# One-hot transpose of the later batches moved from TensorE and PSUM to a DMA transpose on the ACT queue, with a new token-tile order and a separate count pass

A Trainium2 kernel in raw Bass, reviewed for correctness before it was run.

## The reference

~~~python
import numpy as np
import jax
import jax.numpy as jnp
def _softmax(x, axis=-1):
    return jax.nn.softmax(x, axis=axis)
def _gelu(x):
    return jax.nn.gelu(x, approximate=True)
def _silu(x):
    return jax.nn.silu(x)
def _sigmoid(x):
    return jax.nn.sigmoid(x)
def _layernorm(x, axis=-1, eps=1e-05):
    m = jnp.mean(x, axis=axis, keepdims=True)
    v = jnp.var(x, axis=axis, keepdims=True)
    return (x - m) / jnp.sqrt(v + eps)
def _scatter_add(tgt, idx, src, axis=0):
    return tgt.at[idx].add(src)
def _segment_sum(src, seg, n):
    return jax.ops.segment_sum(src, seg, n)
kernel_name = 'mk_conv_seq_d1_conv_nchw1024_r2_447b41'
def setup_inputs(seed: int=0):
    np.random.seed(seed)
    _w = jnp.asarray
    def _rec_inputs():
        import jax
        import jax.numpy as jnp
        _gk = jax.random.key(seed)
        x = -4.65e-05 + 0.9999 * jax.random.normal(jax.random.fold_in(_gk, 1), (8, 512, 32, 48), jnp.float32)
        return x
    x = _rec_inputs()
    def _L0_conv_setup():
        import jax, jax.numpy as jnp
        import numpy as np
        EPS = 1e-12
        key = jax.random.key(seed)
        k1, k2, k3, k4 = jax.random.split(key, 4)
        B, C, H, W_sp = (8, 512, 32, 48)
        N = 40
        x = jax.random.normal(k1, (B, C, H, W_sp), dtype=jnp.float32)
        centroids = jax.random.normal(k2, (N, C), dtype=jnp.float32)
        W = jax.random.normal(k3, (C, C), dtype=jnp.float32) * 0.02
        b = jax.random.normal(k4, (C,), dtype=jnp.float32) * 0.02
        return {'x': x, 'centroids': centroids, 'W': W, 'b': b}
    _L0_conv_all = _L0_conv_setup()
    _L0_conv_in = {k: v for k, v in _L0_conv_all.items() if k in ('centroids', 'W', 'b')}
    del _L0_conv_all
    return {'x': x, 'L0_conv_centroids': _L0_conv_in['centroids'], 'L0_conv_W': _L0_conv_in['W'], 'L0_conv_b': _L0_conv_in['b']}
def reference(x, L0_conv_centroids, L0_conv_W, L0_conv_b):
    import jax
    import jax.numpy as jnp
    def _L0_conv_ref(x, centroids, W, b):
        import jax, jax.numpy as jnp
        import numpy as np
        EPS = 1e-12
        N = centroids.shape[0]
        B = x.shape[0]
        xn = x / jnp.maximum(jnp.linalg.norm(x, axis=1, keepdims=True), EPS)
        cn = centroids / jnp.maximum(jnp.linalg.norm(centroids, axis=1, keepdims=True), EPS)
        sim = jnp.einsum('bchw,nc->bnhw', xn, cn)
        idx = jnp.argmax(sim, axis=1)
        onehot = jax.nn.one_hot(idx, N, dtype=x.dtype)
        sum_x = jnp.einsum('bhwn,bchw->bnc', onehot, x)
        count = jnp.sum(onehot, axis=(1, 2))
        centroids_local = sum_x / jnp.maximum(count, 1.0)[..., None]
        gathered = centroids_local[jnp.arange(B)[:, None, None], idx]
        delta = jnp.transpose(gathered, (0, 3, 1, 2)) - x
        alpha = jnp.exp(-jnp.mean(delta * delta, axis=1, keepdims=True))
        y = x + alpha * delta
        out = jnp.einsum('oc,bchw->bohw', W, y) + b[None, :, None, None]
        return jax.nn.relu(out)
    def _gn(v, G=32, eps=1e-05):
        B_, C_, H_, W_ = v.shape
        g = v.reshape(B_, G, C_ // G, H_, W_)
        m = jnp.mean(g, axis=(2, 3, 4), keepdims=True)
        s = jnp.var(g, axis=(2, 3, 4), keepdims=True)
        return ((g - m) / jnp.sqrt(s + eps)).reshape(v.shape)
    def _ln_c(v, eps=1e-06):
        m = jnp.mean(v, axis=1, keepdims=True)
        s = jnp.var(v, axis=1, keepdims=True)
        return (v - m) / jnp.sqrt(s + eps)
    def _ln_t(v, eps=1e-05):
        m = jnp.mean(v, axis=-1, keepdims=True)
        s = jnp.var(v, axis=-1, keepdims=True)
        return (v - m) / jnp.sqrt(s + eps)
    def _to_tokens(v):
        B_, C_, H_, W_ = v.shape
        return v.reshape(B_, C_, H_ * W_).transpose(0, 2, 1)
    def _from_tokens(t, like):
        B_, C_, H_, W_ = like.shape
        return t.transpose(0, 2, 1).reshape(B_, C_, H_, W_)
    x = _L0_conv_ref(x, L0_conv_centroids, L0_conv_W, L0_conv_b)
    return x
_drawn_inputs = setup_inputs
def setup_inputs(seed=0):
    import zlib
    import numpy as np
    out = dict(_drawn_inputs(seed))
    spreads = {}
    factors = {}
    for name, (base, spread) in spreads.items():
        noise = np.random.default_rng([zlib.crc32(name.encode()), seed]).standard_normal(out[name].shape)
        drawn = base * np.exp(spread * noise) if base else spread * noise
        out[name] = jnp.asarray(drawn.astype(out[name].dtype))
    for name, factor in factors.items():
        out[name] = (out[name] * factor).astype(out[name].dtype)
    return out
~~~

## The kernel before

This version passed the check below.

Parts that the change does not touch are left out, as marked.

~~~python
from contextlib import ExitStack
import numpy as np
import concourse.bass as bass
from concourse import mybir
F32 = mybir.dt.float32
F32R = mybir.dt.float32r
BF16 = mybir.dt.bfloat16
ALU = mybir.AluOpType
ACT = mybir.ActivationFunctionType
AXIS_X = mybir.AxisListType.X
P = 128
BATCH, C, HW, N = 8, 512, 32 * 48, 40
KC = C // P
UNIT = 512
PARTS = HW // UNIT
UNITS = BATCH * PARTS
TILES = UNIT // P
Q = 4
QT = UNIT // Q
BLK = 32
NPAD = 64
HALF = TILES // 2
COPIES = 3
USED = COPIES * N
NK = P
LAG = 2
LOW = P // 2
EPS = 1e-12
TAIL = UNITS - 1 - PARTS
SPLIT = 2
DIRECT = 2
def wait(eng, sem, value):
    if value > 0:
        eng.wait_ge(sem, value)
def y_on_vector(g, h):
    return g == 0 or (g >= TAIL and h == 1)
# ... lines 37 to 49 left out
def build(nc, x, cent, w, bias, out):
    ctx = ExitStack()
    with ctx:
        def sb(name, shape, dt):
            return ctx.enter_context(nc.sbuf_tensor(name, shape, dt))
        def ps(name, shape):
            return ctx.enter_context(nc.psum_tensor(name, shape, F32))
        def sem(name):
            return ctx.enter_context(nc.semaphore(name))
        X = [sb(f"x{j}", [P, KC, HW], F32) for j in range(2)]
        XS = [sb(f"xs{j}", [P, C // BLK, QT], F32) for j in range(2)]
        XT = sb("xt", [P, PARTS, TILES, C], F32)
        XR = sb("xr", [P, SPLIT, TILES, C], F32)
        Z = [sb(f"z{j}", [P, KC, UNIT], F32) for j in range(2)]
        SQ = sb("sq", [P, 2, UNIT], F32)
        upper_sum = sb("upper_sum", [LOW, UNIT], F32)
        SHL = sb("shl", [P, UNIT], F32R)
        YH = [sb(f"yh{j}", [P, KC, UNIT], F32R) for j in range(2)]
        YL = [sb(f"yl{j}", [P, KC, UNIT], F32R) for j in range(2)]
        WH = sb("wh", [P, KC, C], F32R)
        WL = sb("wl", [P, KC, C], F32R)
        OUT = [sb(f"o{j}", [P, KC, UNIT], F32) for j in range(2)]
# ... lines 72 to 78 left out
        G = sb("g", [NK, C], BF16)
# ... lines 80 to 89 left out
        ones = sb("ones", [P, P], F32R)
        select = sb("select", [P, NK], F32R)
        weight = sb("weight", [P, N], BF16)
        cstat = sb("cstat", [P, 7], F32)
        Wraw = OUT[0]
        select0 = OUT[1][:, 0, 0:NK]
        select_rows = select0[:, 0:USED].rearrange("p (r n) -> p r n", r=COPIES)
        craw, csq = SQ[:, 0, :], SQ[:, 1, :]
        column_tiles = (slice(0, N), slice(NPAD, NPAD + N))
        main, gat, fa = ps("main", [P, 2, UNIT]), ps("gat", [P, 2, UNIT]), ps("fa", [P, 2, UNIT])
        al, sumP = ps("al", [P, UNIT]), ps("sump", [P, UNIT])
        simP = [fa[:, 0, 0:256], fa[:, 1, 0:256], fa[:, 0, 256:512]]
        simT = fa[:, :, :].rearrange("p a (s h n) -> p (a s h) n", h=2, n=NPAD)[:, 0:PARTS * TILES, 0:N]
        first = fa[:, 1, 384:384 + PARTS * TILES]
        ohP = fa[:, :, :].rearrange("p a n -> p (a n)").bitcast(BF16)
        def mean(b):
            return al[0:NK, :] if b == 0 else fa[0:NK, 0, :]
        def alpha(g):
            return gat[:, 0, :] if g == 1 else al[:, :]
        x_in = [[sem(f"x_in{j}_{u}") for u in range(PARTS)] for j in range(2)]
        xs_in = [sem(f"xs_in{j}") for j in range(2)]
        w_in, b_in = sem("w_in"), sem("b_in")
        c_in = [sem(f"c_in{j}") for j in range(2)]
        out_done = [sem(f"out_done{j}") for j in range(2)]
        warm_done = sem("warm_done")
        const_done, ident_done = sem("const_done"), sem("ident_done")
        cT_ps, cT_done, norm_step = sem("ct_ps"), sem("ct_done"), sem("norm_step")
        wT_ps, wh_done, wl_done = sem("wt_ps"), sem("wh_done"), sem("wl_done")
        xp_done, xe_dve, xe_act = sem("xp_done"), sem("xe_dve"), sem("xe_act")
        sims_done, simS_done, simT_done = sem("sims_done"), sem("sims_kept"), sem("simt_done")
        arg_step, oh_done, oh3_done = sem("arg_step"), sem("oh_done"), sem("oh3_done")
        ohP_done, ohT_done = sem("ohp_done"), sem("oht_done")
        tr_done, c_done, cop_done = sem("tr_done"), sem("c_done"), sem("cop_done")
        sumsH_done, sumsL_done = sem("sumsh_done"), sem("sumsl_done")
        rc_step, mean_step, rest_step, g_ready = sem("rc_step"), sem("mean_step"), sem("rest_step"), sem("g_ready")
        gat_done, z_done, sq_done = sem("gat_done"), sem("z_done"), sem("sq_done")
        pair_done, s_done, sh_done, sl_done = sem("pair_done"), sem("s_done"), sem("sh_done"), sem("sl_done")
        rest1_done, rest2_done = sem("rest1_done"), sem("rest2_done")
        upper_done, fold_done = sem("upper_done"), sem("fold_done")
        one_done, exp_done, za_done = sem("one_done"), sem("exp_done"), sem("za_done")
        y_pool, y_dve, hi_done = sem("y_pool"), sem("y_dve"), sem("hi_done")
        lo_pool, lo_dve = sem("lo_pool"), sem("lo_dve")
        main_done, relu_done = sem("main_done"), sem("relu_done")
        x_rows = x.rearrange("b (k p) s -> b p k s", p=P)
        x_blocks = x.rearrange("b (m j) s -> b j m s", j=BLK)
        out_rows = out.rearrange("b (k p) s -> b p k s", p=P)
        block = ctx.enter_context(nc.Block())
        def wT(k):
            return (gat[:, 0, :], gat[:, 1, :], main[:, 0, :], main[:, 1, :])[k]
        def span(g):
            return slice(g % PARTS * UNIT, (g % PARTS + 1) * UNIT)
        def pair(h):
            return slice(2 * h, 2 * h + 2)
        def banks(g, h):
            return main if g < DIRECT and h == 1 else gat
        def squares(g, h):
            if g < DIRECT:
                return OUT[g][:, pair(h), :]
            return SQ[:, :, :] if h == 0 else gat[:, :, :]
        def halfword(words, which):
            return words.rearrange("p t c -> p (t c)").bitcast(BF16).rearrange("p (c w) -> p c w", w=2)[:, :, which]
        def plain(b):
            return b == 0
        def wait_y(eng, g, h):
            by_vector, by_pool = made(y_on_vector, g, h)
            if y_on_vector(g, h):
                eng.wait_ge(y_dve, by_vector)
            else:
                eng.wait_ge(y_pool, by_pool)
        def wait_low(eng, g, h):
            by_vector, by_pool = made(low_on_vector, g, h)
            if low_on_vector(g, h):
                eng.wait_ge(lo_dve, by_vector)
            else:
                eng.wait_ge(lo_pool, by_pool)
        @block.sync
        def _(sp):
            def load_x(g):
                b, u = divmod(g, PARTS)
                if b >= 2:
                    for h in range(2):
                        wait_y(sp, g - 2 * PARTS, h)
                sp.dma_start(X[b % 2][:, :, span(g)], x_rows[b, :, :, span(g)]).then_inc(x_in[b % 2][u], 16)
            def load_xs(g):
                wait(sp, tr_done, g - 2 - 2)
                for q in range(Q):
                    at = g % PARTS * UNIT + q * QT
                    sp.dma_start(XS[g % 2][q * BLK:(q + 1) * BLK, :, :], x_blocks[g // PARTS, :, :, at:at + QT]
                                 ).then_inc(xs_in[g % 2], 16)
            def store(g):
                sp.wait_ge(relu_done, KC * (g + 1))
                sp.dma_start(out_rows[g // PARTS, :, :, span(g)], OUT[g % 2][:, :, :]).then_inc(out_done[g % 2], 16)
            sp.dma_start(craw[column_tiles[0], :], cent).then_inc(c_in[0], 16)
            load_x(0)
# ... lines 184 to 216 left out
        def _(pool):
# ... lines 218 to 231 left out
            pool.affine_select(out=select_rows, in_=select_rows, compare_op=ALU.not_equal, fill=1.0,
                               base=-NPAD, pattern=[[0, COPIES], [-1, N]], channel_multiplier=1
                               ).then_inc(ident_done, 1)
            pool.tensor_copy(identb[:, :], ident[:, :]).then_inc(const_done, 1)
            pool.wait_ge(ident_done, 7)
            pool.tensor_copy(select[:, :], select0).then_inc(const_done, 1)
            def y_half(g, h):
# ... lines 239 to 241 left out
                z = Z[g % 2][:, pair(h), :]
                pool.tensor_tensor(z, z, X[g // PARTS % 2][:, pair(h), span(g)], ALU.add).then_inc(y_pool, 1)
            def low_half(g, h):
                if low_on_vector(g, h):
                    return
                pool.wait_ge(hi_done, 2 * g + h + 1)
                wait(pool, main_done, KC * (g - 1))
                pool.tensor_tensor(YL[g % 2][:, pair(h), :], Z[g % 2][:, pair(h), :],
                                   YH[g % 2][:, pair(h), :].bitcast(F32), ALU.subtract).then_inc(lo_pool, 1)
# ... lines 251 to 264 left out
        def _(dve):
            v_ = nc.vector
            def keep_transposed():
                dve.wait_ge(xp_done, 1)
                v_.tensor_copy(XT[:, 0, 0:HALF, :], gat[:, :, :]).then_inc(xe_dve, 1)
            def transpose_half(g, h):
                M = C // BLK
                blocks = slice(h * M // 2, (h + 1) * M // 2)
                if h == 0:
                    dve.wait_ge(xs_in[g % 2], 16 * Q * ((g - PARTS) // 2 + 1))
                    dve.wait_ge(c_done, g - PARTS + 1 if g < 3 * PARTS else g // PARTS * PARTS)
                last = v_.transpose(XT[:, g % PARTS, :, :].rearrange("p t (m j) -> p m t j", j=BLK)[:, blocks, :, :],
                                    XS[g % 2][:, blocks, :])
                if h == 1:
                    last.then_inc(tr_done, 1)
            def second_rest(g):
                dve.wait_ge(rest1_done, splits(g))
# ... lines 282 to 284 left out
            def best_sims(b):
                dve.wait_ge(simT_done, b + 1)
                wait(dve, oh_done, b)
                v_.tensor_reduce(best[:, :], simT, AXIS_X, ALU.max).then_inc(arg_step, 1)
            def first_best(b):
# ... lines 290 to 298 left out
                dve.wait_ge(arg_step, 4 * b + 4)
                wait(dve, c_done, PARTS * b)
                wait(dve, oh3_done, b)
                v_.tensor_tensor(oh[:, :, 0:N], rank[:, :, :], first.unsqueeze(2).to_broadcast(shape), ALU.is_equal
                                 ).then_inc(oh_done, 1)
            def counts(b):
                dve.wait_ge(ohT_done, b + 1)
                wait(dve, g_ready, b)
                v_.tensor_scalar(count1[:, :], count[:, :], 1.0, None, ALU.max).then_inc(rc_step, 1)
                dve.wait_ge(rc_step, 2 * b + 1)
                v_.reciprocal(rcount[:, :], count1[:, :]).then_inc(rc_step, 1)
            def low_clusters(b):
                dve.wait_ge(sumsH_done, b + 1)
                wait(dve, cop_done, b)
                v_.tensor_tensor(sumsL[:, :], sumP[:, :], sumsH[:, :].bitcast(F32), ALU.subtract
                                 ).then_inc(sumsL_done, 1)
# ... lines 315 to 320 left out
            def parts_of_mean(b):
                dve.wait_ge(rest_step, 2 * b + 2)
                wait(dve, gat_done, 2 * PARTS * b)
                v_.scalar_tensor_tensor(out=G[:, :], in0=part[:, :], scalar=below3[:, :], in1=mean(b),
                                        op0=ALU.mult, op1=ALU.add).then_inc(g_ready, 1)
            def delta(g, h):
                dve.wait_ge(gat_done, 2 * g + h + 1)
                if g >= 2:
                    wait_low(dve, g - 2, h)
                v_.tensor_tensor(Z[g % 2][:, pair(h), :], banks(g, h)[:, :, :],
                                 X[g // PARTS % 2][:, pair(h), span(g)], ALU.subtract).then_inc(z_done, 1)
            def add_squares(g):
                upper = squares(g, 1)
# ... lines 334 to 336 left out
                dve.wait_ge(pair_done, 2 * folded(g))
                wait(dve, za_done, 2 * g)
                v_.tensor_tensor(al[:, :], SQ[:, 0, :], upper[:, 1, :], ALU.add).then_inc(s_done, 1)
            def fold(g):
# ... lines 341 to 351 left out
            def y_half(g, h):
# ... lines 353 to 355 left out
                z = Z[g % 2][:, pair(h), :]
                v_.tensor_tensor(z, z, X[g // PARTS % 2][:, pair(h), span(g)], ALU.add).then_inc(y_dve, 1)
            def low_half(g, h):
                if not low_on_vector(g, h):
                    return
                dve.wait_ge(hi_done, 2 * g + h + 1)
                wait(dve, main_done, KC * (g - 1))
                v_.tensor_tensor(YL[g % 2][:, pair(h), :], Z[g % 2][:, pair(h), :],
                                 YH[g % 2][:, pair(h), :].bitcast(F32), ALU.subtract).then_inc(lo_dve, 1)
# ... lines 365 to 369 left out
            v_.memset(oh[:, :, :], 0.0).then_inc(const_done, 1)
            v_.memset(oh3[:, :, USED:NK], 0.0).then_inc(const_done, 1)
            for n in range(N):
                last = v_.memset(weight[:, n:n + 1], float(NPAD - n))
            last.then_inc(const_done, 1)
            dve.wait_ge(norm_step, 4)
            s = lambda c: cstat[:, c:c + 1]
# ... lines 377 to 466 left out
        def _(act):
            a_ = nc.scalar
            def keep_transposed(u, half):
                act.wait_ge(xp_done, 2 * u + half + 1)
                a_.activation(XT[:, u, HALF * half:HALF * (half + 1), :], (gat, main)[half][:, :, :],
                              ACT.Copy).then_inc(xe_act, 1)
            def square(g, h):
                act.wait_ge(z_done, 2 * g + h + 1)
# ... lines 475 to 477 left out
                elif h == 0:
                    wait(act, s_done, folded(g - 1))
                a_.activation(squares(g, h), Z[g % 2][:, pair(h), :], ACT.Square).then_inc(sq_done, 1)
            def move_upper(g):
                act.wait_ge(s_done, folded(g))
                a_.activation(upper_sum[:, :], al[LOW:P, :], ACT.Copy).then_inc(upper_done, 1)
            def high_sum(g):
                act.wait_ge(fold_done, folded(g))
                wait(act, one_done, g)
                a_.activation(SHL[0:LOW, :], al[0:LOW, :], ACT.Copy).then_inc(sh_done, 1)
            def exp(g):
                act.wait_ge(one_done, g + 1)
                a_.activation(alpha(g), alpha(g), ACT.Exp, scale=-1.0 / C).then_inc(exp_done, 1)
            def high_half(g, h):
                wait_y(act, g, h)
                wait(act, main_done, KC * (g - 1))
                a_.activation(YH[g % 2][:, pair(h), :], Z[g % 2][:, pair(h), :], ACT.Copy).then_inc(hi_done, 1)
            def relu(g, o):
                if g < 0:
                    return
                act.wait_ge(main_done, KC * g + o + 1)
                if o == 0:
                    wait(act, out_done[g % 2], 16 * (g // 2))
                a_.activation(OUT[g % 2][:, o, :], main[:, o % 2, :], ACT.Relu, bias=bcol[:, o:o + 1]
                              ).then_inc(relu_done, 1)
            def copy_sims(g):
                b, u = divmod(g, PARTS)
                act.wait_ge(sims_done, g + 1)
                wait(act, simT_done, b)
                dst, src = simS[:, u, :, :].rearrange("p t s -> p (t s)"), simP[u]
                if not plain(b):
                    dst = simS[:, u, :, :].rearrange("p t (q i) -> p q t i", q=Q)
                    src = simP[u].rearrange("p (q t i) -> p q t i", q=Q, t=HALF)
                a_.activation(dst, src, ACT.Copy, scale=cstat[:, 6:7]).then_inc(simS_done, 1)
            def copy_onehot(b):
                act.wait_ge(oh_done, b + 1)
                wait(act, ohP_done, b)
                a_.activation(oh3[:, :, 0:USED].rearrange("p s (r n) -> p s r n", r=COPIES), oh[:, :, 0:N].unsqueeze(2).to_broadcast(
                    [P, PARTS * TILES, COPIES, N]), ACT.Copy).then_inc(oh3_done, 1)
            def evacuate_onehot(b):
                act.wait_ge(ohP_done, b + 1)
                wait(act, g_ready, b)
                wait(act, gat_done, 2 * PARTS * (b - 1))
                a_.activation(ohT[b % 2][:, :], ohP[0:NK, 0:HW], ACT.Copy, accum_out=count[:, :]
                              ).then_inc(ohT_done, 1)
            def copy_sums(b):
                act.wait_ge(c_done, PARTS * (b + 1))
                wait(act, cop_done, b)
                a_.activation(sumsH[:, :], sumP[:, :], ACT.Copy).then_inc(sumsH_done, 1)
            def scale_means(b):
                act.wait_ge(rc_step, 2 * b + 2)
                act.wait_ge(cop_done, b + 1)
                a_.activation(mean(b), mean(b), ACT.Copy, scale=rcount[:, :]).then_inc(mean_step, 1)
            def high_means(b):
                act.wait_ge(mean_step, 2 * b + 1)
                wait(act, g_ready, b)
                a_.activation(part[:, :], mean(b), ACT.Copy).then_inc(mean_step, 1)
            act.wait_ge(norm_step, 1)
            act.wait_ge(cT_ps, 1)
            a_.activation(cT[:, :, 0:N], sumP[:, 0:KC * N].rearrange("p (k n) -> p k n", k=KC),
                          ACT.Copy).then_inc(cT_done, 1)
            for rows, loaded in zip(column_tiles, c_in):
                act.wait_ge(loaded, 16)
                a_.activation(csq[rows, :], craw[rows, :], ACT.Square, accum_out=cstat[rows, 0:1]
                              ).then_inc(norm_step, 1)
            act.wait_ge(norm_step, 3)
            a_.activation(cstat[:, 1:2], cstat[:, 0:1], ACT.Sqrt).then_inc(norm_step, 1)
            act.wait_ge(norm_step, 9)
            a_.activation(warm[:, :], cstat[:, 6:7], ACT.Exp).then_inc(warm_done, 1)
            def high_weights(k):
                act.wait_ge(wT_ps, k + 1)
                a_.activation(WH[:, k, :], wT(k), ACT.Copy).then_inc(wh_done, 1)
            copy_sims(0)
            copy_sims(1)
            keep_transposed(0, 1)
            copy_sims(2)
            keep_transposed(1, 0)
            keep_transposed(1, 1)
            keep_transposed(2, 0)
            keep_transposed(2, 1)
            high_weights(0)
            high_weights(1)
            copy_onehot(0)
            copy_sums(0)
            evacuate_onehot(0)
            high_weights(2)
            scale_means(0)
            high_means(0)
            high_weights(3)
            act.wait_ge(b_in, 16)
            copy_sims(3)
            copy_sims(4)
            square(0, 0)
            copy_sims(5)
            square(0, 1)
            square(1, 0)
            square(1, 1)
            exp(0)
            copy_onehot(1)
            exp(1)
            high_half(0, 0)
            high_half(0, 1)
            high_half(1, 0)
            relu(0, 0)
            relu(0, 1)
            square(2, 0)
            copy_sums(1)
            evacuate_onehot(1)
            square(2, 1)
            scale_means(1)
            high_means(1)
            move_upper(2)
            high_half(1, 1)
            relu(0, 2)
            relu(0, 3)
            high_sum(2)
            for g in range(PARTS, UNITS):
                b, p = divmod(g, PARTS)
                beside = b + 1 < BATCH
                if g > PARTS:
                    relu(g - 3, 3)
                    exp(g - 1)
                square(g, 0)
                if beside and p == 2:
                    copy_sums(b + 1)
                    evacuate_onehot(b + 1)
                    high_half(g - 1, 0)
                    square(g, 1)
                    high_half(g - 1, 1)
                    relu(g - 2, 0)
                    scale_means(b + 1)
                    move_upper(g)
                    high_means(b + 1)
                    high_sum(g)
                    relu(g - 2, 1)
                else:
                    relu(g - 2, 0)
                    if g == PARTS:
# ... lines 616 to 620 left out
                    if beside and p == 0:
                        copy_sims(3 * b + 4)
                    if not beside:
                        relu(g - 2, 1)
                    move_upper(g)
                    if not beside:
                        high_sum(g)
                    high_half(g - 1, 1)
                    if beside and p == 0:
                        relu(g - 2, 1)
                    if beside:
                        high_sum(g)
                    if beside and p == 1:
                        relu(g - 2, 1)
                relu(g - 2, 2)
                if beside and p == 1:
                    copy_onehot(b + 1)
            g = UNITS - 1
            relu(g - 2, 3)
            exp(g)
            relu(g - 1, 0)
            high_half(g, 0)
            relu(g - 1, 1)
            high_half(g, 1)
            relu(g - 1, 2)
            relu(g - 1, 3)
            for o in range(KC):
                relu(g, o)
        @block.tensor
        def _(pe):
            t_ = nc.tensor
            def similarities(g):
                b, u = divmod(g, PARTS)
                pe.wait_ge(x_in[b % 2][u], 16 * (b // 2 + 1))
                if b == 1:
                    pe.wait_ge(ohT_done, 1)
                wait(pe, g_ready, b if b > 1 else 0)
                if u == 2:
                    pe.wait_ge(simS_done, PARTS * b + 1)
                rows = X[b % 2]
                for k in range(KC):
                    for h in range(2):
                        toks = rows[:, k, span(g)]
                        if plain(b):
                            toks = toks[:, h * HALF * P:(h + 1) * HALF * P]
                        else:
                            toks = toks.rearrange("p (q s) -> p q s", q=Q)[:, :, h * HALF * BLK:(h + 1) * HALF * BLK]
                        last = t_.matmul(simP[u][NPAD * h:NPAD * (h + 1), :], cT[:, k, :], toks,
                                         start=(k == 0), stop=(k == KC - 1))
                last.then_inc(sims_done, 1)
            def transpose_sims(b):
                pe.wait_ge(simS_done, PARTS * (b + 1))
                for u in range(PARTS):
                    for t in range(HALF):
                        s = u * HALF + t
                        last = t_.transpose(fa[:, s // 4, (s % 4) * P:(s % 4 + 1) * P], simS[:, u, t, :], ident[:, :])
                last.then_inc(simT_done, 1)
            def slot(u, t):
                return (u * HALF + t % HALF) * 2 + t // HALF
            def transpose_onehot(b):
                pe.wait_ge(oh3_done, b + 1)
                for u in range(PARTS):
                    for t in range(TILES):
                        dst = ohP[0:NK, u * UNIT:(u + 1) * UNIT]
                        if plain(b):
                            dst = dst[:, t * P:(t + 1) * P]
                        else:
                            dst = dst.rearrange("n (q t i) -> n q t i", q=Q, t=TILES)[:, :, t, :]
                        last = t_.transpose(dst, oh3[:, slot(u, t), :], identb[:, :])
                last.then_inc(ohP_done, 1)
            def sum_clusters(b, u):
                opens, closes = u == sum_order(b)[0], u == sum_order(b)[-1]
                if opens:
                    pe.wait_ge(oh_done, b + 1)
                    wait(pe, sumsL_done, b)
                if b > 0:
                    pe.wait_ge(tr_done, PARTS * (b - 1) + u + 1)
                else:
                    pe.wait_ge(xe_dve, 1)
                    pe.wait_ge(xe_act, 2 * u + 1)
                x_parts, onehot = (XT[:, u, :, :].rearrange("p t c -> p (t c)"),), oh[:, :, :]
                if split(PARTS * b + u):
                    pe.wait_ge(oh3_done, b + 1)
                    pe.wait_ge(rest2_done, splits(PARTS * b + u))
                    x_parts = (halfword(XT[:, u, :, :], 1), halfword(XR[:, u, :, :], 1), halfword(XR[:, u, :, :], 0))
                    onehot = oh3[:, :, 0:NPAD]
                for t in range(HALF):
                    for i, x_part in enumerate(x_parts):
                        for h in range(2):
                            tile = HALF * h + t
                            last = t_.matmul(sumP[NPAD * h:NPAD * (h + 1), :], onehot[:, slot(u, tile), :],
                                             x_part[:, tile * C:(tile + 1) * C],
                                             start=(opens and t == 0 and i == 0),
                                             stop=(closes and t == HALF - 1 and i == len(x_parts) - 1))
                last.then_inc(c_done, 1)
            def add_halves(b):
                if b > 0:
                    pe.wait_ge(ohT_done, b + 1)
                pe.wait_ge(sumsH_done, b + 1)
                pe.wait_ge(sumsL_done, b + 1)
                rows = select[:, :]
                t_.matmul(mean(b), rows, sumsH[:, :], start=True, stop=False)
                t_.matmul(mean(b), rows, sumsL[:, :], start=False, stop=True).then_inc(cop_done, 1)
            def gather(g, h):
                b = g // PARTS
                pe.wait_ge(g_ready, b + 1)
                pe.wait_ge(ohT_done, b + 1)
                if g == 0:
                    pe.wait_ge(wl_done, KC // 2 * (h + 1))
                elif g < DIRECT:
                    pe.wait_ge(z_done, 2 * (g - 1) + h + 1)
                elif h == 1:
                    pe.wait_ge(z_done, 2 * g + 1)
                elif g == DIRECT:
                    pe.wait_ge(za_done, 2 * g)
                else:
                    pe.wait_ge(s_done, folded(g - 1))
                for j in range(2):
                    k = 2 * h + j
                    last = t_.matmul(banks(g, h)[:, j, :], G[:, k * P:(k + 1) * P], ohT[b % 2][:, span(g)],
                                     start=True, stop=True)
                last.then_inc(gat_done, 1)
            def sum_squares(g):
                pe.wait_ge(sh_done, folded(g))
                pe.wait_ge(sl_done, folded(g))
                t_.matmul(al[:, :], ones[:, :], SHL[:, :], start=True, stop=True).then_inc(one_done, 1)
            def sum_squares_direct(g):
                for k in range(KC):
                    if k % 2 == 0:
                        pe.wait_ge(sq_done, 2 * g + k // 2 + 1)
                    last = t_.matmul(alpha(g), ones[:, :].bitcast(F32), OUT[g][:, k, :],
                                     start=(k == 0), stop=(k == KC - 1))
                last.then_inc(one_done, 1)
            def convolve(g, o, ks=range(KC)):
                if ks[0] == 0:
                    wait(pe, relu_done, KC * g + o - 1)
                rows = slice(o * P, (o + 1) * P)
                for k in ks:
                    if o == 0 and k % 2 == 0:
                        pe.wait_ge(hi_done, 2 * g + k // 2 + 1)
                        wait_low(pe, g, k // 2)
                    t_.matmul(main[:, o % 2, :], WH[:, k, rows], YH[g % 2][:, k, :], start=(k == 0), stop=False)
                    t_.matmul(main[:, o % 2, :], WH[:, k, rows], YL[g % 2][:, k, :], start=False, stop=False)
                    last = t_.matmul(main[:, o % 2, :], WL[:, k, rows], YH[g % 2][:, k, :], start=False,
                                     stop=(k == KC - 1))
                if ks[-1] == KC - 1:
                    last.then_inc(main_done, 1)
            def transpose_x(u, half):
                if (u, half) == (1, 0):
# ... lines 770 to 772 left out
                for t in range(HALF):
                    at = u * UNIT + (HALF * half + t) * P
                    for k in range(KC):
                        last = t_.transpose((gat, main)[half][:, t, k * P:(k + 1) * P], X[0][:, k, at:at + P],
                                            ident[:, :])
                last.then_inc(xp_done, 1)
            def keep_busy(times):
                for _ in range(times):
# ... lines 781 to 784 left out
            for k in range(KC):
                last = t_.transpose(sumP[:, k * N:(k + 1) * N], craw[0:N, k * P:(k + 1) * P], ident[0:N, 0:N])
            last.then_inc(cT_ps, 1)
            keep_busy(6)
            pe.wait_ge(cT_done, 2)
            def transpose_weights(k):
                pe.wait_ge(w_in, 16)
                pe.wait_ge(xe_act, 4 if k < 2 else 5)
                for o in range(KC):
                    last = t_.transpose(wT(k)[:, o * P:(o + 1) * P], Wraw[:, o, k * P:(k + 1) * P], ident[:, :])
                last.then_inc(wT_ps, 1)
            def high_passes(ks):
                for o in range(2):
                    for k in ks:
                        for weights in (WH, WL):
                            t_.matmul(main[:, o, :], weights[:, k, o * P:(o + 1) * P], YH[0][:, k, :],
                                      start=(k == 0 and weights is WH), stop=False)
            similarities(0)
# ... lines 803 to 805 left out
            similarities(2)
            transpose_x(1, 0)
            transpose_sims(0)
            transpose_x(1, 1)
            transpose_x(2, 0)
            transpose_x(2, 1)
            transpose_weights(0)
            transpose_weights(1)
            pe.wait_ge(const_done, 8)
            sum_clusters(0, 0)
            sum_clusters(0, 1)
            sum_clusters(0, 2)
            transpose_onehot(0)
            transpose_weights(2)
            add_halves(0)
            transpose_weights(3)
            similarities(3)
            similarities(4)
            gather(0, 0)
            gather(0, 1)
            similarities(5)
            gather(1, 0)
            gather(1, 1)
            transpose_sims(1)
            sum_squares_direct(0)
# ... lines 831 to 835 left out
            high_passes(range(2, KC))
            sum_clusters(1, 1)
            wait_low(pe, 0, 0)
            wait_low(pe, 0, 1)
            for o in range(2):
                for k in range(KC):
                    last = t_.matmul(main[:, o, :], WH[:, k, o * P:(o + 1) * P], YL[0][:, k, :],
                                     start=False, stop=(k == KC - 1))
                last.then_inc(main_done, 1)
            gather(2, 0)
            sum_clusters(1, 2)
            gather(2, 1)
            transpose_onehot(1)
            convolve(0, 2, range(0, 2))
            add_halves(1)
            convolve(0, 2, range(2, KC))
            convolve(0, 3)
            for g in range(PARTS, UNITS):
                b, p = divmod(g, PARTS)
                beside = b + 1 < BATCH
                gather(g, 0)
                if beside and p == 2:
                    for u in sum_order(b + 1):
                        sum_clusters(b + 1, u)
                    gather(g, 1)
                    transpose_onehot(b + 1)
                    convolve(g - LAG, 0)
                    add_halves(b + 1)
                else:
                    convolve(g - LAG, 0)
                    if g == PARTS:
                        sum_squares(g - 1)
                    gather(g, 1)
                    if beside and p == 0:
                        similarities(3 * b + 3)
                        similarities(3 * b + 4)
                    if beside and p == 1:
                        similarities(3 * b + 5)
# ... lines 874 to 882 left out
def kernel(x, L0_conv_centroids, L0_conv_W, L0_conv_b):
# ... lines 884 to 888 left out
    arrays = {
        "x": np.ascontiguousarray(x).reshape(BATCH, C, HW),
        "centroids": np.ascontiguousarray(L0_conv_centroids),
        "w": np.ascontiguousarray(L0_conv_W),
        "bias": np.ascontiguousarray(L0_conv_b),
    }
    args = [nc.dram_tensor(n, a.shape, F32, kind="ExternalInput").ap() for n, a in arrays.items()]
    out = nc.dram_tensor("out", (BATCH, C, HW), F32, kind="ExternalOutput").ap()
# ... lines 897 to 900 left out
~~~

## The change

For every batch after the first, the three-copy one-hot `oh3` is turned into `ohT` by one DMA transpose issued from the ACT queue. This takes twelve TensorE transposes and the PSUM evacuation through `ohP` out of the steady loop. The similarity columns are reordered so that a one-hot slot is simply `u * TILES + t`, and `gather` reads `ohT` through a rearranged pattern to restore token order. Cluster counts come from a ScalarE copy of `ohT` with `accum_out`, which uses the idle `simS` as its destination, and the gathers of these batches wait on a new semaphore `ohT_in` in place of `ohT_done`.

~~~diff
--- before.py
+++ after.py
@@ -117,9 +117,9 @@
         wT_ps, wh_done, wl_done = sem("wt_ps"), sem("wh_done"), sem("wl_done")
         xp_done, xe_dve, xe_act = sem("xp_done"), sem("xe_dve"), sem("xe_act")
         sims_done, simS_done, simT_done = sem("sims_done"), sem("sims_kept"), sem("simt_done")
         arg_step, oh_done, oh3_done = sem("arg_step"), sem("oh_done"), sem("oh3_done")
-        ohP_done, ohT_done = sem("ohp_done"), sem("oht_done")
+        ohP_done, ohT_in, ohT_done = sem("ohp_done"), sem("oht_in"), sem("oht_done")
         tr_done, c_done, cop_done = sem("tr_done"), sem("c_done"), sem("cop_done")
         sumsH_done, sumsL_done = sem("sumsh_done"), sem("sumsl_done")
         rc_step, mean_step, rest_step, g_ready = sem("rc_step"), sem("mean_step"), sem("rest_step"), sem("g_ready")
         gat_done, z_done, sq_done = sem("gat_done"), sem("z_done"), sem("sq_done")
@@ -149,8 +149,13 @@
         def halfword(words, which):
             return words.rearrange("p t c -> p (t c)").bitcast(BF16).rearrange("p (c w) -> p c w", w=2)[:, :, which]
         def plain(b):
             return b == 0
+        def wait_onehot(eng, b):
+            if b == 0:
+                eng.wait_ge(ohT_done, 1)
+            else:
+                eng.wait_ge(ohT_in, 16 * b)
         def wait_y(eng, g, h):
             by_vector, by_pool = made(y_on_vector, g, h)
             if y_on_vector(g, h):
                 eng.wait_ge(y_dve, by_vector)
@@ -513,14 +518,23 @@
                 act.wait_ge(oh_done, b + 1)
                 wait(act, ohP_done, b)
                 a_.activation(oh3[:, :, 0:USED].rearrange("p s (r n) -> p s r n", r=COPIES), oh[:, :, 0:N].unsqueeze(2).to_broadcast(
                     [P, PARTS * TILES, COPIES, N]), ACT.Copy).then_inc(oh3_done, 1)
-            def evacuate_onehot(b):
-                act.wait_ge(ohP_done, b + 1)
+            def evacuate_onehot():
+                act.wait_ge(ohP_done, 1)
+                a_.activation(ohT[0][:, :], ohP[0:NK, 0:HW], ACT.Copy, accum_out=count[:, :]
+                              ).then_inc(ohT_done, 1)
+            def transpose_onehot(b):
+                act.wait_ge(oh3_done, b + 1)
+                wait(act, gat_done, 2 * PARTS * (b - 1))
+                act.dma_start_transpose(ohT[b % 2][:, :].rearrange("n (s i) -> n s i", i=P),
+                                        oh3[:, :, :].rearrange("p s n -> p (s n)")).then_inc(ohT_in, 16)
+            def count_onehot(b):
+                wait_onehot(act, b)
+                act.wait_ge(simT_done, b + 1)
                 wait(act, g_ready, b)
-                wait(act, gat_done, 2 * PARTS * (b - 1))
-                a_.activation(ohT[b % 2][:, :], ohP[0:NK, 0:HW], ACT.Copy, accum_out=count[:, :]
-                              ).then_inc(ohT_done, 1)
+                a_.activation(simS[:, :, :, :].rearrange("p u t s -> p (u t s)").bitcast(BF16)[0:NK, 0:HW],
+                              ohT[b % 2][:, :], ACT.Copy, accum_out=count[:, :]).then_inc(ohT_done, 1)
             def copy_sums(b):
                 act.wait_ge(c_done, PARTS * (b + 1))
                 wait(act, cop_done, b)
                 a_.activation(sumsH[:, :], sumP[:, :], ACT.Copy).then_inc(sumsH_done, 1)
@@ -558,9 +572,9 @@
             high_weights(0)
             high_weights(1)
             copy_onehot(0)
             copy_sums(0)
-            evacuate_onehot(0)
+            evacuate_onehot()
             high_weights(2)
             scale_means(0)
             high_means(0)
             high_weights(3)
@@ -573,17 +587,18 @@
             square(1, 0)
             square(1, 1)
             exp(0)
             copy_onehot(1)
+            transpose_onehot(1)
             exp(1)
             high_half(0, 0)
             high_half(0, 1)
+            count_onehot(1)
             high_half(1, 0)
             relu(0, 0)
             relu(0, 1)
             square(2, 0)
             copy_sums(1)
-            evacuate_onehot(1)
             square(2, 1)
             scale_means(1)
             high_means(1)
             move_upper(2)
@@ -598,10 +613,10 @@
                     relu(g - 3, 3)
                     exp(g - 1)
                 square(g, 0)
                 if beside and p == 2:
+                    count_onehot(b + 1)
                     copy_sums(b + 1)
-                    evacuate_onehot(b + 1)
                     high_half(g - 1, 0)
                     square(g, 1)
                     high_half(g - 1, 1)
                     relu(g - 2, 0)
@@ -634,8 +649,9 @@
                         relu(g - 2, 1)
                 relu(g - 2, 2)
                 if beside and p == 1:
                     copy_onehot(b + 1)
+                    transpose_onehot(b + 1)
             g = UNITS - 1
             relu(g - 2, 3)
             exp(g)
             relu(g - 1, 0)
@@ -661,11 +677,11 @@
                 for k in range(KC):
                     for h in range(2):
                         toks = rows[:, k, span(g)]
                         if plain(b):
-                            toks = toks[:, h * HALF * P:(h + 1) * HALF * P]
+                            toks = toks.rearrange("p (t h i) -> p t h i", t=HALF, h=2)[:, :, h, :]
                         else:
-                            toks = toks.rearrange("p (q s) -> p q s", q=Q)[:, :, h * HALF * BLK:(h + 1) * HALF * BLK]
+                            toks = toks.rearrange("p (q t h i) -> p q t h i", q=Q, t=HALF, h=2)[:, :, :, h, :]
                         last = t_.matmul(simP[u][NPAD * h:NPAD * (h + 1), :], cT[:, k, :], toks,
                                          start=(k == 0), stop=(k == KC - 1))
                 last.then_inc(sims_done, 1)
             def transpose_sims(b):
@@ -675,19 +691,13 @@
                         s = u * HALF + t
                         last = t_.transpose(fa[:, s // 4, (s % 4) * P:(s % 4 + 1) * P], simS[:, u, t, :], ident[:, :])
                 last.then_inc(simT_done, 1)
             def slot(u, t):
-                return (u * HALF + t % HALF) * 2 + t // HALF
-            def transpose_onehot(b):
-                pe.wait_ge(oh3_done, b + 1)
-                for u in range(PARTS):
-                    for t in range(TILES):
-                        dst = ohP[0:NK, u * UNIT:(u + 1) * UNIT]
-                        if plain(b):
-                            dst = dst[:, t * P:(t + 1) * P]
-                        else:
-                            dst = dst.rearrange("n (q t i) -> n q t i", q=Q, t=TILES)[:, :, t, :]
-                        last = t_.transpose(dst, oh3[:, slot(u, t), :], identb[:, :])
+                return u * TILES + t
+            def transpose_onehot():
+                pe.wait_ge(oh3_done, 1)
+                for s in range(PARTS * TILES):
+                    last = t_.transpose(ohP[0:NK, s * P:(s + 1) * P], oh3[:, s, :], identb[:, :])
                 last.then_inc(ohP_done, 1)
             def sum_clusters(b, u):
                 opens, closes = u == sum_order(b)[0], u == sum_order(b)[-1]
                 if opens:
@@ -713,19 +723,17 @@
                                              start=(opens and t == 0 and i == 0),
                                              stop=(closes and t == HALF - 1 and i == len(x_parts) - 1))
                 last.then_inc(c_done, 1)
             def add_halves(b):
-                if b > 0:
-                    pe.wait_ge(ohT_done, b + 1)
                 pe.wait_ge(sumsH_done, b + 1)
                 pe.wait_ge(sumsL_done, b + 1)
                 rows = select[:, :]
                 t_.matmul(mean(b), rows, sumsH[:, :], start=True, stop=False)
                 t_.matmul(mean(b), rows, sumsL[:, :], start=False, stop=True).then_inc(cop_done, 1)
             def gather(g, h):
                 b = g // PARTS
                 pe.wait_ge(g_ready, b + 1)
-                pe.wait_ge(ohT_done, b + 1)
+                wait_onehot(pe, b)
                 if g == 0:
                     pe.wait_ge(wl_done, KC // 2 * (h + 1))
                 elif g < DIRECT:
                     pe.wait_ge(z_done, 2 * (g - 1) + h + 1)
@@ -734,12 +742,14 @@
                 elif g == DIRECT:
                     pe.wait_ge(za_done, 2 * g)
                 else:
                     pe.wait_ge(s_done, folded(g - 1))
+                toks = ohT[b % 2][:, span(g)]
+                if not plain(b):
+                    toks = toks.rearrange("n (t q i) -> n q t i", t=TILES, q=Q)
                 for j in range(2):
                     k = 2 * h + j
-                    last = t_.matmul(banks(g, h)[:, j, :], G[:, k * P:(k + 1) * P], ohT[b % 2][:, span(g)],
-                                     start=True, stop=True)
+                    last = t_.matmul(banks(g, h)[:, j, :], G[:, k * P:(k + 1) * P], toks, start=True, stop=True)
                 last.then_inc(gat_done, 1)
             def sum_squares(g):
                 pe.wait_ge(sh_done, folded(g))
                 pe.wait_ge(sl_done, folded(g))
@@ -814,9 +824,9 @@
             pe.wait_ge(const_done, 8)
             sum_clusters(0, 0)
             sum_clusters(0, 1)
             sum_clusters(0, 2)
-            transpose_onehot(0)
+            transpose_onehot()
             transpose_weights(2)
             add_halves(0)
             transpose_weights(3)
             similarities(3)
@@ -844,9 +854,8 @@
                 last.then_inc(main_done, 1)
             gather(2, 0)
             sum_clusters(1, 2)
             gather(2, 1)
-            transpose_onehot(1)
             convolve(0, 2, range(0, 2))
             add_halves(1)
             convolve(0, 2, range(2, KC))
             convolve(0, 3)
@@ -857,9 +866,8 @@
                 if beside and p == 2:
                     for u in sum_order(b + 1):
                         sum_clusters(b + 1, u)
                     gather(g, 1)
-                    transpose_onehot(b + 1)
                     convolve(g - LAG, 0)
                     add_halves(b + 1)
                 else:
                     convolve(g - LAG, 0)
~~~

## The check

The check is the build for the chip, then a run in the instruction-level simulator with its race detector on. The run must end, and the outputs must be finite and agree with the reference within bounds. The ways it can end:

A. it passes
B. a data race: two accesses to the same memory (SBUF, PSUM or DRAM) that nothing orders, a PSUM bank conflict among them
C. a semaphore race: a wait that different increments can meet, or an increment or clear that is not ordered with a wait and can change what the wait sees
D. deadlock or hang: instructions wait on each other for ever, whether the build finds the cycle, the simulator stops, or the run times out
E. NaN or inf turns up in an output or on the way
F. wrong values: finite, but they differ from the reference by more than the check allows
G. a read of memory that was never written or still holds another tile's data, or an access out of bounds
H. the build refuses the kernel: no space, an operand or instruction that the hardware rules do not allow, or a check of the builder such as low-precision accumulation
I. the chip stops the program with an error

## The review, before the run

**Semaphore counts.** `ohP_done` used to rise once per batch. Its only visible increment is now in `transpose_onehot()` on the tensor engine, `last.then_inc(ohP_done, 1)`, which is called once, after `sum_clusters(0, 2)`. Its final value is 1.

Two waits on it remain. `evacuate_onehot()` waits for 1, which is met. `copy_onehot(b)` is unchanged and still says `wait(act, ohP_done, b)`.
- b = 0: the helper skips the wait.
- b = 1: needs 1, met by batch 0.
- b = 2: needs 2, and nothing raises it again.

`copy_onehot(2)` is reached in the main loop at g = 4 (b = 1, p = 1) through `if beside and p == 1: copy_onehot(b + 1)`. ACT runs its stream in order, so it stops there. `transpose_onehot(2)`, `exp(4)`, `square(5, 0)` and all later `relu` calls never issue.

`add_halves(2)` needs `sumsH_done` at 3, which only ACT gives. The stores need `relu_done`. The other engines therefore run out of work as well. Left-out lines are untouched by the change, and the old counts were exact at one per batch, so a hidden second increment is not plausible.

The hazard that this wait guarded is the rewrite of `oh3` while its transpose still reads it. It is already closed, because `count_onehot(1)` waits on `ohT_in` earlier on ACT. The remaining wait protects nothing and can never be met.

**`ohT_in`.** There is one DMA per batch, adding 16, and batch b waits for `16 * b`. The next transpose is issued only after `count_onehot` has waited for the previous one, so two DMAs never fill one count together. Safe.

**`ohT` reuse.** `transpose_onehot(b)` waits for `gat_done` at `2 * PARTS * (b - 1)`, so all gathers of batch b-2 have finished. The count read of that buffer precedes `g_ready`, which those gathers required. Safe.

**`oh3` columns 120 to 127.** DVE zeroes them. TensorE waits `const_done` 8 before batch 0, and ACT reaches the first DMA through `ohP_done` 1. Ordered.

**`simS` as scratch.** `count_onehot` waits `simT_done` at b + 1, so TensorE has read it. The next `copy_sims` needs `sims_done`, which follows `g_ready`, which follows `counts` waiting on this `ohT_done`. The bf16 view needs 1536 elements, which matches 3 × 2 × 128 fp32 words if the unseen allocation has that shape.

**`fa` banks.** `add_halves` dropped its `ohT_done` wait. `mean(b)` for b > 0 now overlaps `simT`, and also `simP[0]` and `simP[2]`, which `similarities` of the next batch writes only after `g_ready`. DVE has finished with `simT` before `oh_done`, and `sumsH_done` depends on that through `c_done`. Batch 0's `ohP` is evacuated before `similarities(3)`, which waits `ohT_done` 1. Safe.

**Layout.** In plain order, column half h holds tile 2t + h. In blocked order the token is q·128 + (2t + h)·32 + i, which matches `XT` from the 32×32 transposes. `simT` is indexed ((u·2 + t)·2 + h), equal to `slot(u, tile)`. The DMA gives `ohT[n, s·128 + q·32 + i]`, and `gather` rearranges (t q i) to (q t i), which is token order. Safe.

**DMA transpose legality.** The data is bf16, there are 128 partitions, the target is SBUF and the issuer is ACT. The Trainium skill's DMA page allows plain transposes only from the SP and ACT queues, and warns of corruption when two transposing streams overlap. Only one stream is used here. The three-dimensional destination form is the one operand that the shown code does not prove.

**Numerics.** Zeros and ones are exact in bf16. `accum_out` sums at most 1536 ones in fp32. Safe.

**Least trust:** `wait(act, ohP_done, b)` in `copy_onehot`.

A 3%, B 3%, C 1%, D 85%, E 0.5%, F 2%, G 1%, H 4%, I 0.5%.

Forecast: D

## The result

The version deadlocked.

~~~text
DeadlockException: Deadlock detected!
simulate(): machine quiescent with 10 timeline(s) still parked — deadlock:
  core 0 I-117: parked on SemWait { wait: SyncWait { sync_type: semaphore, id: 164, ant_name: Some("relu_done"), wait_mode: sem_ge_imm, wait_value: Some(12), wait_reg: None }, receive_overhead_ns: 0 }
  core 0 I-1590: parked on SemWait { wait: SyncWait { sync_type: semaphore, id: 132, ant_name: Some("ohp_done"), wait_mode: sem_ge_imm, wait_value: Some(2), wait_reg: None }, receive_overhead_ns: 8 }
  core 0 I-1592: parked on DeviceAcquire { device: Engine { engine: Activation, component: WAIT_STAGE }, role: OTHER, parts: DeviceParts { mask: 65535, mode: 0 } }
  core 0 I-2806: parked on SemWait { wait: SyncWait { sync_type: semaphore, id: 131, ant_name: Some("oh3_done"), wait_mode: sem_ge_imm, wait_value: Some(3), wait_reg: None }, receive_overhead_ns: 12 }
  core 0 I-337: parked on SemWait { wait: SyncWait { sync_type: semaphore, id: 157, ant_name: Some("za_done"), wait_mode: sem_ge_imm, wait_value: Some(9), wait_reg: None }, receive_overhead_ns: 35 }
  core 0 I-339: parked on DeviceAcquire { device: Engine { engine: Pool, component: WAIT_STAGE }, role: OTHER, parts: DeviceParts { mask: 65535, mode: 0 } }
  core 0 I-341: parked on DeviceAcquire { device: Engine { engine: Pool, component: WAIT_STAGE }, role: OTHER, parts: DeviceParts { mask: 65535, mode: 0 } }
  core 0 I-772: parked on SemWait { wait: SyncWait { sync_type: semaphore, id: 156, ant_name: Some("exp_done"), wait_mode: sem_ge_imm, wait_value: Some(5), wait_reg: None }, receive_overhead_ns: 7 }
  core 0 I-774: parked on DeviceAcquire { device: Engine { engine: DVE, component: WAIT_STAGE }, role: OTHER, parts: DeviceParts { mask: 65535, mode: 0 } }
  core 0 I-776: parked on DeviceAcquire { device: Engine { engine: DVE, component: WAIT_STAGE }, role: OTHER, parts: DeviceParts { mask: 65535, mode: 0 } }
  Core 0: ACT is stuck at I-1590 (Activation, kernel.py:520): ohp_done (Sem132) is 1 and must be >= 2. Everything found on this core that adds to it has run; PE I-2436 (Matmult, kernel.py:699) is the last in program order.
  Core 0: SP is stuck at I-117 (DMACopy, kernel.py:186): relu_done (Sem164) is 11 and must be >= 12. ACT I-1595 (Activation, kernel.py:506) would add 1, but comes 3 instructions after I-1590, where ACT is stuck; 84 more instructions would add to it.
[cut]
~~~

## The repair

A later version passed the same check. Against the failing version:

~~~diff
--- before.py
+++ after.py
@@ -510,19 +510,23 @@
                 act.wait_ge(sims_done, g + 1)
                 wait(act, simT_done, b)
                 dst, src = simS[:, u, :, :].rearrange("p t s -> p (t s)"), simP[u]
                 if not plain(b):
                     dst = simS[:, u, :, :].rearrange("p t (q i) -> p q t i", q=Q)
                     src = simP[u].rearrange("p (q t i) -> p q t i", q=Q, t=HALF)
                 a_.activation(dst, src, ACT.Copy, scale=cstat[:, 6:7]).then_inc(simS_done, 1)
             def copy_onehot(b):
                 act.wait_ge(oh_done, b + 1)
-                wait(act, ohP_done, b)
+                if b > 0:
+                    if b == 1:
+                        act.wait_ge(ohP_done, 1)
+                    else:
+                        act.wait_ge(ohT_in, 16 * (b - 1))
                 a_.activation(oh3[:, :, 0:USED].rearrange("p s (r n) -> p s r n", r=COPIES), oh[:, :, 0:N].unsqueeze(2).to_broadcast(
                     [P, PARTS * TILES, COPIES, N]), ACT.Copy).then_inc(oh3_done, 1)
             def evacuate_onehot():
                 act.wait_ge(ohP_done, 1)
                 a_.activation(ohT[0][:, :], ohP[0:NK, 0:HW], ACT.Copy, accum_out=count[:, :]
                               ).then_inc(ohT_done, 1)
             def transpose_onehot(b):
                 act.wait_ge(oh3_done, b + 1)
                 wait(act, gat_done, 2 * PARTS * (b - 1))
~~~

## Why

**The fault.** The change took the per-batch TensorE transposes away but left one wait that counted them. Before the change, `transpose_onehot(b)` on TensorE ended in `last.then_inc(ohP_done, 1)` and ran once per batch. After it, `transpose_onehot()` takes no batch and is called once, after `sum_clusters(0, 2)`. Its end value is 1.

On ACT, `copy_onehot(b)` still says `wait(act, ohP_done, b)`:
- b = 0: the helper skips a zero value.
- b = 1: needs 1, which batch 0 gave.
- b = 2: needs 2, which nothing can give.

**Waiter and holder in code order.** The one increment of `ohP_done` lies in TensorE's prologue and has long since run. The waiter is the first `copy_onehot` of ACT's main loop, at the end of trip g = 4 (b = 1, p = 1). There is no cycle here: no engine holds back a second increment of `ohP_done`, because that increment no longer exists.

The tool says the same: "ohp_done (Sem132) is 1 and must be >= 2", and everything that adds to it "has run". By the diff's numbering, kernel.py:520 is the activation in `copy_onehot`. Line 699 is the TensorE transpose of the one-hot.

**What then stops.**
- SP: ACT had done four relus each for units 0 and 1, then `relu(2, 0)` to `relu(2, 2)`, which is 11. The store of unit 2 needs 4 × 3 = 12. The missing one is `relu(g - 3, 3)` at g = 5, behind the stuck copy. The total also closes: 11 + 1 + 84 = 96 = 24 × 4.
- `exp_done` at 5: the fifth is `exp(4)`, also issued by ACT at g = 5.
- `oh3_done` at 3: only `copy_onehot(2)` gives it. On TensorE the shown wait of that value is in `sum_clusters(2, u)`, for a part that is split.

Pool's wait on `za_done` at 9 sits in lines left out, so its link to the chain is not shown. The tool text is also cut.

**The repair.** It touches only `copy_onehot`. For b = 1 it keeps `act.wait_ge(ohP_done, 1)`, since batch 0 is still transposed on TensorE. For later batches it uses `act.wait_ge(ohT_in, 16 * (b - 1))`. Batch 2 then needs 16, which the DMA of `transpose_onehot(1)` gives. That line removes the fault.

This is a cure and does not merely silence the check. The old wait kept the copy from overwriting `oh3` while TensorE's transpose still read it. The new one waits for the DMA that now reads `oh3`.

For b above 1 the ordering is also implied by earlier waits on ACT:
- `count_onehot(b - 1)` comes before `copy_onehot(b)` and waits for the same 16 × (b − 1).
- The other visible reader of `oh3`, `sum_clusters`, is covered by `copy_sums(b - 1)`, which waits for `c_done` at 3b.

Dropping the wait for b above 1 should therefore also end the deadlock. That is not run.

The rest of the change stayed as it was, and the later version passed. The DMA transpose, the rearranged `gather` and the count into `simS` are therefore not at fault under this check.

## On a chip

A chip would hang too: by the code nothing raises `ohP_done` past 1, so ACT would never pass the wait for 2. The Trainium skill's page on debugging hangs lists unsatisfiable semaphore waits among the causes of kernel-level hangs; no run on a chip is shown.

## The review in hindsight

The review was right, in cause and letter. The deciding step was to count the increments of `ohP_done` after the change ("Its final value is 1") and then look for every wait left on it, the one in the unchanged `copy_onehot` included. It set b = 0, 1, 2 against that total and named the trip, g = 4, which agrees with the tool's 1 against 2 and with `relu_done` at 11.

Two small gaps. It gave `add_halves(2)` as the reason TensorE runs out of work, but the parked wait is `oh3_done` at 3, which fits the earlier `sum_clusters(2, u)`. It also treated the transpose as the only reader that the wait guards. `sum_clusters` reads `oh3[:, :, 0:NPAD]` as well, for a part that is split; `copy_sums(b - 1)`, which comes before `copy_onehot(b)` on ACT, closes that.

## What to carry to other kernels

When a producer is moved to another engine or to a DMA, list every wait on its old semaphore, in functions the change does not touch as well, and compare the largest value waited for with the increments that remain. A first trip that skips the wait and a second that is met by the prologue can hide the fault until the third. Move each such wait to the semaphore of the operation that now does the access it guards, with its own step: 16 per DMA in place of 1. Check too which other accesses the old wait covered by program order, and that where two DMAs on one semaphore are in flight together no wait takes less than their total, since parts of both can then meet a count before the first has finished.
